# A change to a kernel

A Trainium2 kernel in Tile. Each change is traced through the code before it is run; then its result is given, and at the end why.

## The inputs

From the reference program:

~~~python
kernel_name = 'mk_adj_preln_d2_adj_256_8bd7a6'
def setup_inputs(seed: int = 0):
    np.random.seed(seed)
    _w = jnp.asarray
    def _rec_inputs():
        import jax
        import jax.numpy as jnp
        _gk = jax.random.key(seed)
        x = -0.0002928 + 1 * jax.random.normal(jax.random.fold_in(_gk, 1), (16, 1024, 256), jnp.float32)
        _a = jax.random.bernoulli(jax.random.fold_in(_gk, 2), 0.00390625, (1024, 1024))
        _a = jnp.logical_or(_a, jnp.swapaxes(_a, -1, -2))
        _a = jnp.logical_or(_a, jnp.eye(1024, dtype=bool))
        _af = _a.astype(jnp.float32)
        _af = _af * jax.random.uniform(jax.random.fold_in(_gk, 3), (1024, 1024), jnp.float32, 0.05, 5.06092)
        adj = _af
        return x, adj
    x, adj = _rec_inputs()
    def _L0_gnn_setup():
        import jax, jax.numpy as jnp
        import numpy as np
        HEADS = 4
        key = jax.random.key(seed)
        k1, k2, k3 = jax.random.split(key, 3)
        B, N, C = (16, 1024, 256)
        x = jax.random.normal(k1, (B, N, C), dtype=jnp.float32)
        para = jnp.ones((1, C, 32, 32), dtype=jnp.float32)
        adj = jax.random.normal(k2, (N, N), dtype=jnp.float32)
        kv_w = jax.random.normal(k3, (C, 2 * C), dtype=jnp.float32) * 0.02
        return {'x': x, 'para': para, 'adj': adj, 'kv_w': kv_w}
    _L0_gnn_all = _L0_gnn_setup()
    _L0_gnn_in = {k: v for k, v in _L0_gnn_all.items() if k in ('para', 'kv_w', )}
    del _L0_gnn_all
    def _L1_gnn_setup():
        import jax, jax.numpy as jnp
        import numpy as np
        EPS = 1e-05
        def _batchnorm(x, gamma, beta):
            mu = jnp.mean(x, axis=0)
            var = jnp.var(x, axis=0)
            return (x - mu) * jax.lax.rsqrt(var + EPS) * gamma + beta
        key = jax.random.key(seed)
        ks = jax.random.split(key, 4)
        b, n, d, h, o = (32, 2048, 256, 512, 256)
        features = jax.random.normal(ks[0], (b, n, d), dtype=jnp.float32)
        A = jax.random.uniform(ks[1], (n, n), dtype=jnp.float32)
        lim1 = float(np.sqrt(6.0 / (d + h)))
        W1 = jax.random.uniform(ks[2], (h, d), minval=-lim1, maxval=lim1, dtype=jnp.float32)
        b1 = jnp.zeros((h,), jnp.float32)
        lim2 = float(np.sqrt(6.0 / (h + o)))
        W2 = jax.random.uniform(ks[3], (o, h), minval=-lim2, maxval=lim2, dtype=jnp.float32)
        b2 = jnp.zeros((o,), jnp.float32)
        g1 = jnp.ones((h,), jnp.float32)
        be1 = jnp.zeros((h,), jnp.float32)
        g2 = jnp.ones((o,), jnp.float32)
        be2 = jnp.zeros((o,), jnp.float32)
        return {'features': features, 'A': A, 'W1': W1, 'b1': b1, 'g1': g1, 'be1': be1, 'W2': W2, 'b2': b2, 'g2': g2, 'be2': be2}
    _L1_gnn_all = _L1_gnn_setup()
    _L1_gnn_in = {k: v for k, v in _L1_gnn_all.items() if k in ('W1', 'b1', 'g1', 'be1', 'W2', 'b2', 'g2', 'be2', )}
    del _L1_gnn_all
    return {
        "x": x,
        "adj": adj,
        "L0_gnn_para": _L0_gnn_in["para"],
        "L0_gnn_kv_w": _L0_gnn_in["kv_w"],
        "L1_gnn_W1": _L1_gnn_in["W1"],
        "L1_gnn_b1": _L1_gnn_in["b1"],
        "L1_gnn_g1": _L1_gnn_in["g1"],
        "L1_gnn_be1": _L1_gnn_in["be1"],
        "L1_gnn_W2": _L1_gnn_in["W2"],
        "L1_gnn_b2": _L1_gnn_in["b2"],
        "L1_gnn_g2": _L1_gnn_in["g2"],
        "L1_gnn_be2": _L1_gnn_in["be2"],
    }
~~~

## The kernel

This version passes the check below. Lines that stand in the diff are not repeated here, as marked.

~~~python
import math
from contextlib import ExitStack
import concourse.bass as bass
import concourse.tile as tile
from concourse import mybir
from concourse._compat import with_exitstack
from concourse.masks import make_identity
F32 = mybir.dt.float32
AF = mybir.ActivationFunctionType
ALU = mybir.AluOpType
AX = mybir.AxisListType
PSUM = bass.MemoryType.PSUM
DRAM = bass.MemoryType.DRAM
P = 128
HEADS = 4
EPS = 1e-5
@with_exitstack
def gnn_two_layers_kernel(
    ctx: ExitStack,
    tc: tile.TileContext,
    x: bass.AP,
    adj: bass.AP,
    adj_t: bass.AP,
    para: bass.AP,
    kv_w: bass.AP,
    w1_t: bass.AP,
    w2_t: bass.AP,
    vecs: bass.AP,
    out: bass.AP,
):
    nc = tc.nc
    B, N, C = x.shape
    H1 = w1_t.shape[1]
    NT = N // P
    CC = C // P
    HC = H1 // P
# ... lines 37 to 45 stand in the diff
    dram = ctx.enter_context(tc.tile_pool(name="dram", bufs=1, space=DRAM))
    ident = const.tile([P, P], F32, name="ident")
    make_identity(nc, ident)
    neg_half = const.tile([P, NT], F32, name="neg_half")
    nc.gpsimd.memset(neg_half, -0.5)
    vec = const.tile([P, 18], F32, name="vec")
    nc.sync.dma_start(out=vec, in_=vecs)
    b1, g1, be1 = (vec[:, i * HC : (i + 1) * HC] for i in range(3))
    b2, g2, be2 = (vec[:, 3 * HC + i * CC : 3 * HC + (i + 1) * CC] for i in range(3))
# ... lines 55 to 64 stand in the diff
        nc.gpsimd.tensor_tensor(dst, tmp, neg_half[:, : dst.shape[1]], op=ALU.pow)
    def layers(shifted):
        kind = "s" if shifted else "f"
        st = ExitStack()
        big = st.enter_context(tc.tile_pool(name=f"big_{kind}", bufs=1))
        p1 = st.enter_context(tc.tile_pool(name=f"p1_{kind}", bufs=1))
        p2 = st.enter_context(tc.tile_pool(name=f"p2_{kind}", bufs=2))
        p3 = st.enter_context(tc.tile_pool(name=f"p3_{kind}", bufs=3))
        p4 = st.enter_context(tc.tile_pool(name=f"p4_{kind}", bufs=4))
# ... lines 74 to 91 stand in the diff
            return t
        load_x(0)
        kvw = big.tile([P, CC, 2 * C], F32, name="kvw")
        nc.sync.dma_start(out=kvw, in_=kv_w.rearrange("(k p) j -> p k j", p=P))
# ... lines 96 to 106 stand in the diff
                pt = bank(f"cbp_{name}_{g}")
                for j in range(4):
                    nc.tensor.transpose(pt[:, j * P : (j + 1) * P], cb[:, j, :], ident)
                nc.scalar.copy(dst[:, g * FB : (g + 1) * FB], pt)
# ... lines 111 to 198 stand in the diff
                        t = g * (FB // P) + j
# ... lines 200 to 279 stand in the diff
            if b == B - 1:
                parts.sort(key=lambda part: part[1])
            for g, j in parts:
# ... lines 283 to 322 stand in the diff
                    pass
        def shifted_attention(b):
            for hd in range(HEADS):
                k, e = divmod(hd, 2)
                r = slice(e * HD, (e + 1) * HD)
                for t in range(NT):
                    name = f"{b}_{hd}_{t}"
                    sc = ps_sc.tile([P, N], F32, tag="sc", name=f"sc_{name}")
                    for g in range(NH):
                        nc.tensor.matmul(
                            sc[:, g * FB : (g + 1) * FB],
                            qs[b][k][r, t * P : (t + 1) * P],
                            ks[b][k][r, g * FB : (g + 1) * FB],
                            start=True,
                            stop=True,
                        )
                    sm = p2.tile([P, 3], F32, tag="smx", name=f"smx_{name}")
                    nc.vector.tensor_reduce(sm[:, 0:1], sc, AX.X, ALU.max, negate=True)
                    pr = p5.tile([P, N], F32, tag="p", name=f"p_{name}")
                    nc.scalar.activation(
                        pr, sc, AF.Exp, bias=sm[:, 0:1], accum_out=sm[:, 1:2]
                    )
                    nc.vector.reciprocal(sm[:, 2:3], sm[:, 1:2])
                    pt = p5.tile([P, N], F32, tag="p", name=f"pt_{name}")
                    for g in range(NH):
                        tp = bank(f"tp_{name}_{g}")
                        for j in range(FB // P):
                            m = g * (FB // P) + j
                            nc.tensor.transpose(
                                tp[:, j * P : (j + 1) * P], pr[:, m * P : (m + 1) * P], ident
                            )
                        nc.scalar.copy(pt[:, g * FB : (g + 1) * FB], tp)
                    po = bank(f"po_{name}")
                    for m in range(NT):
                        nc.tensor.matmul(
                            po[:, :HD],
                            pt[:, m * P : (m + 1) * P],
                            vs[b][k][:, m, r],
                            start=(m == 0),
                            stop=(m == NT - 1),
                        )
                    dst = xs[b][:, t, hd * HD : (hd + 1) * HD]
                    nc.vector.scalar_tensor_tensor(
                        dst, po[:, :HD], sm[:, 2:3], dst, op0=ALU.mult, op1=ALU.add
                    )
        def scores(b, k, f, g):
            made = []
            for m in (2 * g, 2 * g + 1):
                sc = ps_sc.tile([P, 2, FB], F32, tag="sc", name=f"sc_{b}_{k}_{f}_{m}")
                for e in range(2):
                    r = slice(e * HD, (e + 1) * HD)
                    nc.tensor.matmul(
                        sc[:, e, :],
                        ks[b][k][r, m * P : (m + 1) * P],
                        qs[b][k][r, f * FB : (f + 1) * FB],
                        start=True,
                        stop=True,
                    )
                pr = p5.tile([P, 2, FB], F32, tag="p", name=f"p_{b}_{k}_{f}_{m}")
                nc.scalar.activation(pr, sc, AF.Exp)
                made.append(pr)
            return made
        class Unit:
            def __init__(self, b, k, f):
# ... lines 387 to 395 stand in the diff
                    self.held = None
                else:
                    nc.vector.tensor_add(self.acc, self.acc, pr)
            def values(self, g, prs):
                b, k, f = self.at
                if g == 0:
                    self.o = ps_o.tile([P, FB], F32, tag="o", name=f"o_{self.name}")
                for i, pr in enumerate(prs):
                    m = 2 * g + i
                    for e in range(2):
                        r = slice(e * HD, (e + 1) * HD)
                        nc.tensor.matmul(
                            self.o[r, :],
                            vs[b][k][:, m, r],
                            pr[:, e, :],
                            start=(m == 0),
# ... lines 412 to 472 stand in the diff
                        unit.add(adds.pop(0))
                    if cost is None:
                        break
# ... lines 476 to 499 stand in the diff
        yp = st.enter_context(tc.tile_pool(name=f"yp_{kind}", bufs=1))
        xp = st.enter_context(tc.tile_pool(name=f"xp_{kind}", bufs=5))
        io = st.enter_context(tc.tile_pool(name=f"io_{kind}", bufs=3))
        ps = st.enter_context(tc.tile_pool(name=f"ps_{kind}", bufs=4, space=PSUM))
        def affine(stats, gamma, beta, n, name):
            mv = wp.tile([P, n, 2], F32, name=f"mv_{name}")
            sm = wp.tile([P, 4, n], F32, name=f"sm_{name}")
            for j in range(n):
                nc.vector.bn_aggr(mv[:, j, :], stats[:, j].rearrange("p a s -> p (a s)"))
            s, sh, rstd, tmp = (sm[:, i, :] for i in range(4))
            rsqrt(rstd, mv[:, :, 1], EPS, tmp)
            nc.vector.tensor_mul(s, rstd, gamma)
            nc.vector.tensor_mul(sh, mv[:, :, 0], s)
            nc.vector.tensor_sub(sh, beta, sh)
            return s, sh
        xos = []
        def load_x1():
            b = len(xos)
            pool, tag = (xp, "xo") if b % 8 < 5 else (io, "yin")
            xo = pool.tile([P, NT, C], F32, tag=tag, name=f"xo_{kind}_{b}")
            nc.sync.dma_start(out=xo, in_=x1_d[b])
            xos.append(xo)
        with st:
            w2 = wp.tile([P, HC, C], F32, name="w2")
            nc.sync.dma_start(out=w2, in_=w2_t.rearrange("(k p) c -> p k c", p=P))
            s1, sh1 = affine(stats1, g1, be1, HC, "1")
            y2 = [yp.tile([P, CC, N], F32, name=f"y2_{kind}_{b}") for b in range(B)]
            for i in range(B * NH):
                b, g = divmod(i, NH)
                y = io.tile([P, HC, FB], F32, tag="yin", name=f"yin_{kind}_{i}")
                nc.sync.dma_start(out=y, in_=y1_d[i])
                for j in range(HC):
                    nc.scalar.activation(
                        y[:, j, :],
                        y[:, j, :],
                        AF.Relu,
                        bias=sh1[:, j : j + 1],
                        scale=s1[:, j : j + 1],
                    )
                for k in range(CC):
                    pz = ps.tile([P, FB], F32, tag="pz", name=f"pz_{kind}_{i}_{k}")
                    for j in range(HC):
                        nc.tensor.matmul(
                            pz,
                            w2[:, j, k * P : (k + 1) * P],
                            y[:, j, :],
                            start=(j == 0),
                            stop=(j == HC - 1),
                        )
                    dst = y2[b][:, k, g * FB : (g + 1) * FB]
                    nc.vector.tensor_scalar_add(dst, pz, b2[:, k : k + 1])
                    nc.vector.bn_stats(stats2[:, k, i, :], dst)
                if i % 4 == 3 and len(xos) < 5:
                    load_x1()
                if i == B * NH // 2 and midway is not None:
                    midway(ps.tile([P, FB], F32, tag="pz", name=f"good_{kind}")[:, 0:1])
            s2, sh2 = affine(stats2, g2, be2, CC, "2")
            for b in range(B):
                while len(xos) < min(b + 8, B):
                    load_x1()
                xo = xos[b]
                for k in range(CC):
                    nc.scalar.activation(
                        y2[b][:, k, :],
                        y2[b][:, k, :],
                        AF.Identity,
                        bias=sh2[:, k : k + 1],
                        scale=s2[:, k : k + 1],
                    )
                for g in range(NT // 2):
                    pt = ps.tile([P, 2, C], F32, tag="pz", name=f"pt_{kind}_{b}_{g}")
                    for j in range(2):
                        t = 2 * g + j
                        for k in range(CC):
                            nc.tensor.transpose(
                                pt[:, j, k * P : (k + 1) * P],
                                y2[b][:, k, t * P : (t + 1) * P],
                                ident,
                            )
                    dst = xo[:, 2 * g : 2 * g + 2, :]
                    nc.vector.tensor_add(dst, pt, dst)
                nc.gpsimd.dma_start(out=out[b].rearrange("(t p) c -> p t c", p=P), in_=xo)
    fp = ctx.enter_context(tc.tile_pool(name="fp", bufs=1))
# ... lines 583 to 594 stand in the diff
    again = nc.values_load(bad[0:1, 0:1], min_val=0, max_val=P)
    with tc.If(again > 0):
        layers(True)
        second("s")
def kernel(**inputs):
    import numpy as _np
    import concourse.bacc as _bacc
    from concourse.bass_utils import run_bass_kernel_spmd as _run
    a = {k: _np.asarray(v) for k, v in inputs.items()}
    B, N, C = a["x"].shape
    def columns(v):
        return v.reshape(-1, P).T
    arrays = {
        "x": a["x"],
        "adj": a["adj"],
        "adj_t": a["adj"].T,
        "para": a["L0_gnn_para"].reshape(C, N),
        "kv_w": a["L0_gnn_kv_w"],
        "w1_t": a["L1_gnn_W1"].T,
        "w2_t": a["L1_gnn_W2"].T,
        "vecs": _np.concatenate(
            [columns(a["L1_gnn_" + n]) for n in ("b1", "g1", "be1", "b2", "g2", "be2")], axis=1
        ),
    }
    arrays = {f"in_{k}_dram": _np.ascontiguousarray(v) for k, v in arrays.items()}
    nc = _bacc.Bacc("TRN2", target_bir_lowering=False, num_devices=1)
    args = [
        nc.dram_tensor(k, v.shape, mybir.dt.from_np(v.dtype), kind="ExternalInput").ap()
        for k, v in arrays.items()
    ]
    args.append(nc.dram_tensor("out_0_dram", (B, N, C), F32, kind="ExternalOutput").ap())
    with tile.TileContext(nc) as tc:
        gnn_two_layers_kernel(tc, *args)
    r = _run(nc, [arrays], core_ids=[0])
    return r.results[0]["out_0_dram"]
~~~

## The check

Each version is built for the chip and then run in the instruction-level simulator with its race detector on. The run must end, and the outputs must be finite and agree with the reference within bounds. A version can fail by a data race, a semaphore race, a deadlock, NaN or inf, wrong values, a read of memory that it has not written, or a refusal by the build. The simulator fills memory that was never written with NaN and refuses most reads of bytes that still belong to an earlier tile. Tile gives a tile its slot at its first write; tiles of one tag take their slots in the order in which the code first writes them, while other ready work may be reordered; a deadlock over slots is found when the kernel is built.

## Change 1, to the kernel above

~~~diff
--- before.py
+++ after.py
@@ -37,9 +37,9 @@
     HD = C // HEADS
     FB = 512
     NH = N // FB
-    QW = 256
-    NQ = N // QW
-    TH = NT // 2
+    TH = 2
+    NP = NT // TH
+    HW = P // 2
     NG = NT // 2
     SCALE = (1.0 + 1e-06) / (math.sqrt(HD) + 1e-06)
     const = ctx.enter_context(tc.tile_pool(name="const", bufs=1))
@@ -55,10 +55,11 @@
     stats1 = const.tile([P, HC, B * NH, 6], F32, name="stats1")
     stats2 = const.tile([P, CC, B * NH, 6], F32, name="stats2")
     x1_d = [dram.tile([P, NT, C], F32, name=f"x1_d{b}") for b in range(B)]
+    aht_d = dram.tile([NH, NP, P, TH, FB], F32, name="aht_d")
     y1_d = [dram.tile([P, HC, FB], F32, name=f"y1_d{i}") for i in range(B * NH)]
     UNITS = B * CC * NH
-    seen = const.tile([P, 2, UNITS], F32, name="seen")
-    ones = const.tile([P, HD], F32, name="ones")
+    seen = const.tile([P, UNITS, FB // P, 2], F32, name="seen")
+    ones = const.tile([P, 1], F32, name="ones")
     nc.gpsimd.memset(ones, 1.0)
     def rsqrt(dst, src, add, tmp):
         nc.gpsimd.tensor_scalar_add(tmp, src, add)
@@ -74,18 +75,28 @@
         p5 = st.enter_context(tc.tile_pool(name=f"p5_{kind}", bufs=5))
         ps_sc = st.enter_context(tc.tile_pool(name=f"ps_sc_{kind}", bufs=2, space=PSUM))
         ps_o = st.enter_context(tc.tile_pool(name=f"ps_o_{kind}", bufs=1, space=PSUM))
-        ps_mm = st.enter_context(tc.tile_pool(name=f"ps_mm_{kind}", bufs=3, space=PSUM))
+        ps_t = st.enter_context(tc.tile_pool(name=f"ps_t_{kind}", bufs=1, space=PSUM))
+        ps_mm = st.enter_context(tc.tile_pool(name=f"ps_mm_{kind}", bufs=2, space=PSUM))
         xs, hs, hts, ats, qs, ks, vs = {}, {}, {}, {}, {}, {}, {}
+        norms, csums, cbcs, weighted = {}, {}, {}, {}
         def bank(name):
             return ps_mm.tile([P, FB], F32, tag="mm", name=name)
+        def product(dst, left, right, start, stop):
+            for e in range(2):
+                r = slice(e * HW, (e + 1) * HW)
+                nc.tensor.matmul(dst[r], left[:, r], right, start=start, stop=stop)
         def load_x(b):
             xs[b] = p3.tile([P, NT, C], F32, tag="x", name=f"x_{b}")
-            nc.sync.dma_start(out=xs[b], in_=x[b].rearrange("(t p) c -> p t c", p=P))
+            for half in range(2):
+                t = slice(half * NT // 2, (half + 1) * NT // 2)
+                nc.sync.dma_start(
+                    out=xs[b][:, t], in_=x[b].rearrange("(t p) c -> p t c", p=P)[:, t]
+                )
         def load_adj(q, th, name):
-            t = p3.tile([P, TH, QW], F32, tag="adj", name=name)
+            t = p4.tile([P, TH, FB], F32, tag="adj", name=name)
             nc.sync.dma_start(
                 out=t,
-                in_=adj[th * TH * P : (th + 1) * TH * P, q * QW : (q + 1) * QW].rearrange(
+                in_=adj[th * TH * P : (th + 1) * TH * P, q * FB : (q + 1) * FB].rearrange(
                     "(t p) m -> p t m", p=P
                 ),
             )
@@ -96,11 +107,10 @@
         para_sb = big.tile([P, CC, N], F32, name="para_sb")
         nc.sync.dma_start(out=para_sb, in_=para.rearrange("(k p) n -> p k n", p=P))
         w1 = big.tile([P, CC, H1], F32, name="w1")
-        aht = big.tile([P, NT, N], F32, name="aht")
-        rows = big.tile([P, NQ, NT], F32, name="rows")
+        rows = big.tile([P, NH, NT], F32, name="rows")
         def broadcast_row(dst, col, name):
             for g in range(NT // 4):
-                cb = p1.tile([P, 4, P], F32, tag="cb", name=f"cb_{name}_{g}")
+                cb = p2.tile([P, 4, P], F32, tag="cb", name=f"cb_{name}_{g}")
                 nc.vector.tensor_copy(
                     cb, col[:, 4 * g : 4 * g + 4].unsqueeze(2).to_broadcast([P, 4, P])
                 )
@@ -111,88 +121,75 @@
                 yield 0.5
         def graph():
             nc.sync.dma_start(out=w1, in_=w1_t.rearrange("(k p) j -> p k j", p=P))
-            for t in range(NT):
-                nc.sync.dma_start(
-                    out=aht[:, t, :], in_=adj_t.rearrange("(t p) n -> p t n", p=P)[:, t, :]
-                )
+            def load(t, name):
+                tile_ = p4.tile([P, N], F32, tag="adj", name=f"{name}_{t}")
+                nc.sync.dma_start(out=tile_, in_=adj_t[t * P : (t + 1) * P, :])
+                return tile_
             sm = big.tile([P, 6, NT], F32, name="deg")
             row, diag, col, deg, tmp, dinv = (sm[:, i, :] for i in range(6))
             nc.vector.tensor_reduce(row, rows.rearrange("p q t -> p t q"), AX.X, ALU.add)
-            yield 0.5
             for t in range(NT):
-                blk = aht[:, t, t * P : (t + 1) * P]
-                nc.vector.tensor_add(blk, blk, ident)
-                db = p1.tile([P, P], F32, tag="cb", name=f"db_{t}")
-                nc.vector.tensor_mul(db, blk, ident)
+                a = load(t, "at1")
+                db = p2.tile([P, P], F32, tag="cb", name=f"db_{t}")
+                nc.vector.tensor_mul(db, a[:, t * P : (t + 1) * P], ident)
                 nc.vector.tensor_reduce(diag[:, t : t + 1], db, AX.X, ALU.add)
-                nc.vector.tensor_reduce(col[:, t : t + 1], aht[:, t, :], AX.X, ALU.add)
-                yield 1.0
+                nc.vector.tensor_reduce(col[:, t : t + 1], a, AX.X, ALU.add)
+                yield 0.0
             nc.vector.tensor_add(deg, col, row)
             nc.vector.tensor_sub(deg, deg, diag)
             rsqrt(dinv, deg, 1.0, tmp)
-            yield 2.0
+            yield 0.0
             dbc = p1.tile([P, N], F32, tag="cbc", name="dbc")
             yield from broadcast_row(dbc, dinv, "deg")
             for t in range(NT):
+                a = load(t, "at2")
+                blk = a[:, t * P : (t + 1) * P]
+                nc.vector.tensor_add(blk, blk, ident)
                 nc.vector.scalar_tensor_tensor(
-                    aht[:, t, :], aht[:, t, :], dinv[:, t : t + 1], dbc, op0=ALU.mult, op1=ALU.mult
+                    a, a, dinv[:, t : t + 1], dbc, op0=ALU.mult, op1=ALU.mult
                 )
-                yield 1.0
-        csums = {}
+                for g in range(NH):
+                    nc.gpsimd.dma_start(
+                        out=aht_d[g, t // TH, :, t % TH, :], in_=a[:, g * FB : (g + 1) * FB]
+                    )
+                yield 0.0
         def norm_relu(b, first):
             tag = "a" if first else "b"
             src = xs[b]
             st6 = p2.tile([P, NT, 6], F32, tag="st6", name=f"st6_{tag}_{b}")
             mv = p2.tile([P, NT, 2], F32, tag="mv", name=f"mv_{tag}_{b}")
             sm = p2.tile([P, 3, NT], F32, tag="lnsm", name=f"lnsm_{tag}_{b}")
-            rstd, shift, tmp = (sm[:, i, :] for i in range(3))
-            for t in range(NT):
-                nc.vector.bn_stats(st6[:, t, :], src[:, t, :])
-                nc.vector.bn_aggr(mv[:, t, :], st6[:, t, :])
-            rsqrt(rstd, mv[:, :, 1], EPS, tmp)
-            nc.vector.scalar_tensor_tensor(
-                shift, mv[:, :, 0], -1.0, rstd, op0=ALU.mult, op1=ALU.mult
-            )
             if first:
                 csums[b] = p2.tile([P, NT], F32, tag="csum", name=f"csum_{b}")
-            h = p1.tile([P, NT, C], F32, tag="h", name=f"h_{tag}_{b}")
+            h = p2.tile([P, NT, C], F32, tag="h", name=f"h_{tag}_{b}")
             hs[tag, b] = h
-            for t in range(NT):
-                nc.scalar.activation(
-                    h[:, t, :],
-                    src[:, t, :],
-                    AF.Relu,
-                    bias=shift[:, t : t + 1],
-                    scale=rstd[:, t : t + 1],
-                    accum_out=csums[b][:, t : t + 1] if first else None,
+            for half in range(2):
+                ts = range(half * NT // 2, (half + 1) * NT // 2)
+                sl = slice(ts[0], ts[-1] + 1)
+                rstd, shift, tmp = (sm[:, i, sl] for i in range(3))
+                for t in ts:
+                    nc.vector.bn_stats(st6[:, t, :], src[:, t, :])
+                    nc.vector.bn_aggr(mv[:, t, :], st6[:, t, :])
+                rsqrt(rstd, mv[:, sl, 1], EPS, tmp)
+                nc.vector.scalar_tensor_tensor(
+                    shift, mv[:, sl, 0], -1.0, rstd, op0=ALU.mult, op1=ALU.mult
                 )
-            yield 0.0
-        def queries(b):
-            h, csum = hs["a", b], csums[b]
-            cbc = p1.tile([P, N], F32, tag="cbc", name=f"cbc_{b}")
-            yield from broadcast_row(cbc, csum, f"c{b}")
-            def weights(q, th):
-                a = load_adj(q, th, f"adj_{b}_{q}_{th}")
-                w = p3.tile([P, TH, QW], F32, tag="w", name=f"w_{b}_{q}_{th}")
-                if b == 0:
-                    nc.vector.tensor_reduce(
-                        rows[:, q, th * TH : (th + 1) * TH], a, AX.X, ALU.add
-                    )
-                for t in range(TH):
+                for t in ts:
                     nc.scalar.activation(
-                        w[:, t, :],
-                        cbc[:, q * QW : (q + 1) * QW],
-                        AF.Abs,
-                        bias=csum[:, th * TH + t : th * TH + t + 1],
-                        scale=-1.0,
-                    )
-                nc.scalar.activation(w, w, AF.Tanh, scale=-0.5 / C)
-                nc.vector.scalar_tensor_tensor(w, w, 1.0, a, op0=ALU.add, op1=ALU.mult)
-                return w
-            ws = [weights(0, 0), weights(0, 1)]
-            ht = p1.tile([P, CC, N], F32, tag="ht", name=f"ht_{b}")
-            hts[b] = ht
+                        h[:, t, :],
+                        src[:, t, :],
+                        AF.Relu,
+                        bias=sm[:, 1, t : t + 1],
+                        scale=sm[:, 0, t : t + 1],
+                        accum_out=csums[b][:, t : t + 1] if first else None,
+                    )
+                yield 0.0
+        def transposed(b):
+            h = hs["a", b]
+            hts[b] = []
             for k in range(CC):
+                ht = p3.tile([P, N], F32, tag="ht", name=f"ht_{b}_{k}")
+                hts[b].append(ht)
                 for g in range(NH):
                     pt = bank(f"htp_{b}_{k}_{g}")
                     for j in range(FB // P):
@@ -200,80 +197,120 @@
                         nc.tensor.transpose(
                             pt[:, j * P : (j + 1) * P], h[:, t, k * P : (k + 1) * P], ident
                         )
-                    nc.scalar.copy(ht[:, k, g * FB : (g + 1) * FB], pt)
+                    copy = nc.scalar.copy if g else nc.vector.tensor_copy
+                    copy(ht[:, g * FB : (g + 1) * FB], pt)
                     yield 0.5
+        def weights(b, upto):
+            csum, cbc = csums[b], cbcs[b]
+            made = weighted.setdefault(b, [])
+            while len(made) <= min(upto, NH * NP - 1):
+                q, th = divmod(len(made), NP)
+                a = load_adj(q, th, f"adj_{b}_{q}_{th}")
+                w = p3.tile([P, TH, FB], F32, tag="w", name=f"w_{b}_{q}_{th}")
+                if b == 0:
+                    nc.vector.tensor_reduce(
+                        rows[:, q, th * TH : (th + 1) * TH], a, AX.X, ALU.add
+                    )
+                for t in range(TH):
+                    nc.scalar.activation(
+                        w[:, t, :],
+                        cbc[:, q * FB : (q + 1) * FB],
+                        AF.Abs,
+                        bias=csum[:, th * TH + t : th * TH + t + 1],
+                        scale=-1.0,
+                    )
+                nc.scalar.activation(w, w, AF.Tanh, scale=-0.5 / C)
+                nc.vector.scalar_tensor_tensor(w, w, 1.0, a, op0=ALU.add, op1=ALU.mult)
+                made.append(w)
+        def differences(b):
+            cbcs[b] = p1.tile([P, N], F32, tag="cbc", name=f"cbc_{b}")
+            yield from broadcast_row(cbcs[b], csums[b], f"c{b}")
+            weights(b, 2)
+        def queries(b):
+            h = hs["a", b]
             qs[b] = [p4.tile([P, N], F32, tag="q", name=f"q_{b}_{k}") for k in range(CC)]
-            for q in range(NQ):
-                now, ws = ws, []
-                for k in range(CC):
-                    pg = bank(f"pg_{b}_{q}_{k}")
-                    for t in range(NT):
-                        nc.tensor.matmul(
-                            pg[:, :QW],
-                            h[:, t, k * P : (k + 1) * P],
-                            now[t // TH][:, t % TH, :],
-                            start=(t == 0),
-                            stop=(t == NT - 1),
-                        )
-                    dst = qs[b][k][:, q * QW : (q + 1) * QW]
-                    nc.vector.tensor_mul(dst, pg[:, :QW], para_sb[:, k, q * QW : (q + 1) * QW])
-                    nc.scalar.activation(dst, dst, AF.Relu, scale=SCALE)
-                    if q + 1 < NQ:
-                        ws.append(weights(q + 1, k))
-                    yield 3.5
+            for q in range(NH):
+                cols = slice(q * FB, (q + 1) * FB)
+                pgs = [bank(f"pg_{b}_{q}_{k}") for k in range(CC)]
+                for th in range(NP):
+                    i = q * NP + th
+                    weights(b, i + 2)
+                    for k in range(CC):
+                        for j in range(TH):
+                            t = th * TH + j
+                            product(
+                                pgs[k],
+                                h[:, t, k * P : (k + 1) * P],
+                                weighted[b][i][:, j, :],
+                                t == 0,
+                                t == NT - 1,
+                            )
+                        if th == NP - 1:
+                            dst = qs[b][k][:, cols]
+                            nc.vector.tensor_mul(dst, pgs[k], para_sb[:, k, cols])
+                            nc.scalar.activation(dst, dst, AF.Relu, scale=SCALE)
+                        yield 1.71
         def keys_values(b):
             ht = hts[b]
-            ks[b] = [p3.tile([P, N], F32, tag="k", name=f"k_{b}_{k}") for k in range(CC)]
+            ks[b] = [p4.tile([P, N], F32, tag="k", name=f"k_{b}_{k}") for k in range(CC)]
             for j in range(CC):
                 for g in range(NH):
+                    cols = slice(g * FB, (g + 1) * FB)
                     pk = bank(f"pk_{b}_{j}_{g}")
                     for k in range(CC):
-                        nc.tensor.matmul(
-                            pk,
-                            kvw[:, k, j * P : (j + 1) * P],
-                            ht[:, k, g * FB : (g + 1) * FB],
-                            start=(k == 0),
-                            stop=(k == CC - 1),
-                        )
-                    nc.scalar.copy(ks[b][j][:, g * FB : (g + 1) * FB], pk)
-                    yield 1.75
-            vs[b] = [p3.tile([P, NT, P], F32, tag="v", name=f"v_{b}_{k}") for k in range(CC)]
+                        product(
+                            pk, kvw[:, k, j * P : (j + 1) * P], ht[k][:, cols], k == 0, k == CC - 1
+                        )
+                    nc.scalar.copy(ks[b][j][:, cols], pk)
+                    yield 1.71
+            vs[b] = [p4.tile([P, NT, P], F32, tag="v", name=f"v_{b}_{k}") for k in range(CC)]
             for g in range(NT // 2):
                 pv = bank(f"pv_{b}_{g}").rearrange("p (j c) -> p j c", j=2)
                 for j in range(2):
                     t = 2 * g + j
                     for k in range(CC):
-                        nc.tensor.matmul(
+                        product(
                             pv[:, j, :],
-                            ht[:, k, t * P : (t + 1) * P],
+                            ht[k][:, t * P : (t + 1) * P],
                             kvw[:, k, C : 2 * C],
-                            start=(k == 0),
-                            stop=(k == CC - 1),
+                            k == 0,
+                            k == CC - 1,
                         )
                 for k in range(CC):
                     nc.vector.tensor_copy(
                         vs[b][k][:, 2 * g : 2 * g + 2, :], pv[:, :, k * P : (k + 1) * P]
                     )
-                yield 1.75
+                yield 1.71
         def aggregate(b):
             h = hs["b", b]
-            at = p1.tile([P, NH, CC, FB], F32, tag="ht", name=f"at_{b}")
-            ats[b] = at
+            pieces = []
+            def load(upto):
+                while len(pieces) <= min(upto, NH * NP - 1):
+                    g, th = divmod(len(pieces), NP)
+                    a = p4.tile([P, TH, FB], F32, tag="adj", name=f"aht_{b}_{g}_{th}")
+                    nc.sync.dma_start(out=a, in_=aht_d[g, th])
+                    pieces.append(a)
+            ats[b] = []
             for g in range(NH):
-                for k in range(CC):
-                    pa = bank(f"pa_{b}_{g}_{k}")
-                    for t in range(NT):
-                        nc.tensor.matmul(
-                            pa,
-                            h[:, t, k * P : (k + 1) * P],
-                            aht[:, t, g * FB : (g + 1) * FB],
-                            start=(t == 0),
-                            stop=(t == NT - 1),
-                        )
-                        if t % 4 == 3 and t + 1 < NT:
-                            yield 3.45
-                    nc.vector.tensor_copy(at[:, g, k, :], pa)
-                    yield 3.45
+                at = p3.tile([P, CC, FB], F32, tag="ht", name=f"at_{b}_{g}")
+                ats[b].append(at)
+                pas = [bank(f"pa_{b}_{g}_{k}") for k in range(CC)]
+                for th in range(NP):
+                    i = g * NP + th
+                    load(i + 2)
+                    for k in range(CC):
+                        for j in range(TH):
+                            t = th * TH + j
+                            product(
+                                pas[k],
+                                h[:, t, k * P : (k + 1) * P],
+                                pieces[i][:, j, :],
+                                t == 0,
+                                t == NT - 1,
+                            )
+                        if th == NP - 1:
+                            nc.vector.tensor_copy(at[:, k, :], pas[k])
+                        yield 1.71
         def hidden(b):
             at = ats[b]
             parts = [(g, j) for g in range(NH) for j in range(HC)]
@@ -283,40 +320,50 @@
                 i = b * NH + g
                 py = bank(f"py_{i}_{j}")
                 for k in range(CC):
-                    nc.tensor.matmul(
-                        py,
-                        w1[:, k, j * P : (j + 1) * P],
-                        at[:, g, k, :],
-                        start=(k == 0),
-                        stop=(k == CC - 1),
+                    product(
+                        py, w1[:, k, j * P : (j + 1) * P], at[g][:, k, :], k == 0, k == CC - 1
                     )
                 y = p2.tile([P, FB], F32, tag="y", name=f"y_{i}_{j}")
                 nc.scalar.activation(y, py, AF.Identity, bias=b1[:, j : j + 1])
                 nc.vector.bn_stats(stats1[:, j, i, :], y)
                 nc.gpsimd.dma_start(out=y1_d[i][:, j, :], in_=y)
-                yield 1.75
+                yield 1.71
         def normed(b):
+            yield from norm_relu(b, False)
             nc.gpsimd.dma_start(out=x1_d[b], in_=xs[b])
-            yield from norm_relu(b, False)
         def load_and_norm(b):
             load_x(b)
             yield 0.0
             yield from norm_relu(b, True)
+        def weave(main, *sides):
+            side = (piece for part in sides for piece in part)
+            for cost in main:
+                yield cost + next(side, 0.0)
+            yield from side
         def background(b):
+            nothing = iter(())
+            more = b + 1 < B
             if b == 0:
-                yield from graph()
-            if b + 1 < B:
-                yield from queries(b + 1)
-            if b > 0:
-                yield from normed(b - 1)
-            if b + 1 < B:
-                yield from keys_values(b + 1)
-            if b > 0:
-                yield from aggregate(b - 1)
+                yield from weave(queries(1), graph())
+                yield from keys_values(1)
+                yield from load_and_norm(2)
+            else:
+                if more:
+                    yield from weave(queries(b + 1), normed(b - 1))
+                    yield from keys_values(b + 1)
+                else:
+                    yield from normed(b - 1)
+                yield from weave(
+                    aggregate(b - 1), load_and_norm(b + 2) if b + 2 < B else nothing
+                )
+            products = hidden(b - 1) if b > 0 else nothing
+            for _ in range(HC):
+                if b > 0:
+                    yield next(products)
             if b + 2 < B:
-                yield from load_and_norm(b + 2)
-            if b > 0:
-                yield from hidden(b - 1)
+                yield from differences(b + 2)
+                yield from transposed(b + 2)
+            yield from products
         def run(*parts):
             for part in parts:
                 for _ in part:
@@ -387,9 +434,10 @@
                 self.at = (b, k, f)
                 self.name = f"{b}_{k}_{f}"
                 self.acc = None
+                self.ends = k == CC - 1
             def add(self, pr):
                 if self.acc is None:
-                    self.acc = p1.tile([P, 2, FB], F32, tag="acc", name=f"acc_{self.name}")
+                    self.acc = p2.tile([P, 2, FB], F32, tag="acc", name=f"acc_{self.name}")
                     self.held = pr
                 elif self.held is not None:
                     nc.vector.tensor_add(self.acc, self.held, pr)
@@ -412,61 +460,66 @@
                             stop=(m == NT - 1),
                         )
                 if g == NG - 1:
-                    self.os = p1.tile([P, FB], F32, tag="os", name=f"os_{self.name}")
+                    self.os = p2.tile([P, FB], F32, tag="os", name=f"os_{self.name}")
                     nc.scalar.copy(self.os, self.o)
-            def divide(self):
-                b, k, f = self.at
-                sums = bank(f"sums_{self.name}")
-                for e in range(2):
-                    r = slice(e * HD, (e + 1) * HD)
-                    nc.tensor.matmul(
-                        sums[r, :], ones, self.acc[:, e, :], start=True, stop=True
-                    )
-                inv = p1.tile([P, FB], F32, tag="inv", name=f"inv_{self.name}")
-                nc.vector.reciprocal(inv, sums)
-                nc.vector.tensor_mul(self.os, self.os, inv)
-                u = (b * CC + k) * NH + f
-                nc.vector.tensor_reduce(seen[:, 0, u : u + 1], inv, AX.X, ALU.max)
-                nc.vector.tensor_reduce(seen[:, 1, u : u + 1], inv, AX.X, ALU.min)
             def finish(self):
                 b, k, f = self.at
-                pt = bank(f"ot_{self.name}")
-                for j in range(FB // P):
+                J = FB // P
+                sums = ps_o.tile([P, J, 2], F32, tag="o", name=f"sums_{self.name}")
+                for j in range(J):
+                    for e in range(2):
+                        nc.tensor.matmul(
+                            sums[:, j, e : e + 1],
+                            self.acc[:, e, j * P : (j + 1) * P],
+                            ones,
+                            start=True,
+                            stop=True,
+                        )
+                inv = seen[:, (b * CC + k) * NH + f]
+                nc.vector.reciprocal(inv, sums)
+                pt = ps_t.tile([P, FB], F32, tag="ot", name=f"ot_{self.name}")
+                for j in range(J):
                     nc.tensor.transpose(
                         pt[:, j * P : (j + 1) * P], self.os[:, j * P : (j + 1) * P], ident
                     )
-                dst = xs[b][:, f * (FB // P) : (f + 1) * (FB // P), k * P : (k + 1) * P]
-                nc.vector.tensor_add(dst, pt.rearrange("p (j c) -> p j c", c=P), dst)
-        def attention(first_step):
+                nc.vector.tensor_mul(
+                    self.os.rearrange("p (j e c) -> p j e c", e=2, c=HD),
+                    pt.rearrange("p (j e c) -> p j e c", e=2, c=HD),
+                    inv.unsqueeze(3).to_broadcast([P, J, 2, HD]),
+                )
+                dst = xs[b][:, f * J : (f + 1) * J, k * P : (k + 1) * P]
+                nc.vector.tensor_add(dst, self.os.rearrange("p (j c) -> p j c", c=P), dst)
+        def attention():
             units = [Unit(b, k, f) for b in range(B) for k in range(CC) for f in range(NH)]
             steps = [(u, g) for u in units for g in range(NG)]
             per_graph = CC * NH * NG
-            before = None
-            bg, done = iter(()), 0.0
-            for s in range(len(steps) + 1):
+            before = ended = None
+            bg, done, total = iter(()), 0.0, 0.0
+            for s in range(len(steps) + 2):
+                adds = []
+                if s < len(steps):
+                    unit, g = steps[s]
+                    b = unit.at[0]
+                    if s % per_graph == 0:
+                        run(bg)
+                        bg, done = background(b), 0.0
+                        total = 41.0 * (b + 1 < B) + 41.0 * (b > 0) + 3.0 * (b + 2 < B)
+                        total -= 12.0 * (b == B - 1)
+                    made = scores(*unit.at, g)
+                    adds = list(made)
+                    due = total * (s % per_graph + 1) / per_graph
+                else:
+                    due += 3.0
+                if ended is not None:
+                    ended.finish()
+                    if ended.at[0] == B - 1 and ended.ends:
+                        yield
                 ended = None
                 if before is not None:
-                    (unit, g), prs = before
-                    unit.values(g, prs)
-                    if g == NG - 1:
-                        unit.divide()
-                        ended = unit
-                if s == len(steps):
-                    ended.finish()
-                    break
-                unit, g = steps[s]
-                b = unit.at[0]
-                if s % per_graph == 0:
-                    run(bg)
-                    bg, done = background(b), 0.0
-                    total = (27.0 + 14.0 + 3.0) * (b + 1 < B) + (27.6 + 14.0) * (b > 0)
-                    total += 22.0 * (b == 0)
-                prs = scores(*unit.at, g)
-                due = total * (s % per_graph + 1) / per_graph
-                if ended is not None and b == B - 1:
-                    ended.finish()
-                    ended = None
-                adds = list(prs)
+                    (last, g_last), prs = before
+                    last.values(g_last, prs)
+                    if g_last == NG - 1:
+                        ended = last
                 while done < due:
                     cost = next(bg, None)
                     if adds:
@@ -476,24 +529,29 @@
                     done += cost
                 for pr in adds:
                     unit.add(pr)
-                if ended is not None:
-                    ended.finish()
-                before = (steps[s], prs)
+                before = (steps[s], made) if s < len(steps) else None
             run(bg)
         with st:
             if shifted:
                 for b in range(B):
                     if b == 0:
-                        run(norm_relu(0, True), queries(0), graph(), keys_values(0))
+                        run(norm_relu(0, True))
                     else:
-                        run(load_and_norm(b), queries(b), keys_values(b))
+                        run(load_and_norm(b))
+                    run(differences(b), transposed(b), queries(b))
+                    if b == 0:
+                        run(graph())
+                    run(keys_values(b))
                     shifted_attention(b)
                     run(normed(b), aggregate(b), hidden(b))
             else:
                 with tc.manual_schedule(engines={mybir.EngineType.PE}):
-                    run(norm_relu(0, True), queries(0), keys_values(0), load_and_norm(1))
-                    attention(0)
-                    run(normed(B - 1), aggregate(B - 1), hidden(B - 1))
+                    run(norm_relu(0, True), differences(0), transposed(0), keys_values(0))
+                    run(weave(queries(0), load_and_norm(1)), differences(1), transposed(1))
+                    end = normed(B - 1)
+                    for _ in attention():
+                        next(end)
+                    run(end, aggregate(B - 1), hidden(B - 1))
     def second(kind, midway=None):
         st = ExitStack()
         wp = st.enter_context(tc.tile_pool(name=f"wp_{kind}", bufs=1))
@@ -583,12 +641,13 @@
     bad = fp.tile([1, 1], mybir.dt.int32, name="bad")
     def flag(good):
         ext = fp.tile([P, 4], F32, name="ext")
-        nc.vector.tensor_reduce(ext[:, 0:1], seen[:, 0, :], AX.X, ALU.max)
-        nc.vector.tensor_reduce(ext[:, 1:2], seen[:, 1, :], AX.X, ALU.min)
+        flat = seen.rearrange("p u j e -> p (u j e)")
+        nc.vector.tensor_reduce(ext[:, 0:1], flat, AX.X, ALU.max)
+        nc.vector.tensor_reduce(ext[:, 1:2], flat, AX.X, ALU.min)
         nc.vector.tensor_scalar(ext[:, 0:1], ext[:, 0:1], 1e25, None, op0=ALU.is_le)
         nc.vector.tensor_scalar(ext[:, 1:2], ext[:, 1:2], 1e-30, None, op0=ALU.is_ge)
         nc.vector.tensor_mul(ext[:, 2:3], ext[:, 0:1], ext[:, 1:2])
-        nc.tensor.matmul(good[0:1, :], ext[:, 2:3], ones[:, 0:1], start=True, stop=True)
+        nc.tensor.matmul(good[0:1, :], ext[:, 2:3], ones, start=True, stop=True)
         nc.vector.tensor_scalar(bad, good[0:1, :], -1.0, float(P), op0=ALU.mult, op1=ALU.add)
     layers(False)
     second("f", flag)
~~~

### Trace

1. Hunks in order.
- Constants: QW and NQ go; TH = 2, NP = 8 // 2 = 4, HW = 64. NT = 8, NH = 2, CC = 2, HC = 4, NG = 4, B = 16.
- New DRAM tile aht_d [2, 4, 128, 2, 512]; seen becomes [P, 64, 4, 2]; ones becomes [P, 1].
- PSUM: ps_t (1 bank) is added and ps_mm goes from 3 to 2. `product` splits a matmul into two 64-column halves. x is loaded in two DMAs; tag adj moves to p4.
- aht and the old rows go; cb moves to p2.
- graph streams adj_t twice through tag adj and stores to aht_d. norm_relu works in halves; h moves to p2.
- transposed, weights, differences and queries replace the old queries. Two pg banks are open together over four th steps.
- keys_values uses tags k and v in p4; aggregate reads aht_d with two open pa banks; hidden uses `product`.
- weave interleaves a main and a side generator; background is rebuilt around it.
- Unit: acc and os move to p2; divide goes; finish uses tag o for sums and ps_t for ot. attention becomes a generator with two extra steps.
- The shifted and ordinary drivers and flag are adapted.

2. PSUM total. sc is [P, 2, FB] in fp32, 4 KiB or two banks, times 2 slots: 4 banks. With o 1, ot 1 and mm 2, the sum is 8. It fits the eight banks exactly, and tag mm has two slots with nothing spare.

3. SBUF growth, per partition: cb +2, h +8, adj 12 to 16 (+4), ht 8 to 12 (+4), k +4, v +4, acc +4, os +2, seen +1.5, inv −2, aht −32 KiB. The net is about −0.5 KiB, so the change brings no new space pressure in `layers()`.

4. Is `product` legal? `dst[r]` with r = 0:64, then 64:128, takes `left[:, r]`, 64 columns, so the output starts at partition 0 or 64. The Trainium skill's PSUM page says that a starting matmul clears the bits of its bank only in the quadrants it writes. Half e = 1 with start=True therefore leaves partitions 0–63 alone, and each half accumulates t = 0..7 in its own quadrants. In pv, j = 0 is complete before j = 1 starts in the same bank, and only bits are cleared. This holds.

5. finish: for each j, e one matmul of acc [128, 128] with ones [128, 1] writes column (j, e), start and stop both True. No column accumulates, so clearing neighbouring bits does no harm. inv is seen[:, u], [P, 4, 2], matching sums. The row of os after the transpose is the query, and its column is e * 64 + c, so the broadcast over [P, 4, 2, 64] puts each reciprocal on its own head half. Values are right.

6. Tag o, one slot. At step s with g = 3 the adds of that step are issued; at s+1 `last.values` writes the last of o and copies os; at s+2 `ended.finish()` writes sums before `last.values(0)` of the next unit opens its o. The order o, sums, o has each last reader ahead of the next first write. At the end, s = 512 * 1 gives values for the final unit (16 * 2 * 2 units * 4 steps = 256 steps).
Correction: the step count is 256, so that iteration is s = 256, and s = 257 finishes the unit and yields. Loop bounds `len(steps) + 2` cover both.

7. Main and side in the prologue: `weave(queries(0), load_and_norm(1))`. queries(0) holds pg_0_q_0 and pg_0_q_1, both mm slots, from th = 0 to th = 3. Does the side ask for an mm bank? load_and_norm only uses DMA, vector, gpsimd and scalar work, so no third bank is asked for. The rows for b == 0 are all written by weights(0, 0..7) here, before graph reads them.

8. Next, `weave(queries(1), graph())` in background(0). queries yields 2 * 4 * 2 = 16 times, and `yield cost + next(side, 0.0)` advances graph once after each main piece.
- Calls 1 to 8 of graph: the first runs the row reduction and t = 0; each of the eight ends at the `yield 0.0` inside the at1 loop.
- Call 9: deg, rsqrt(dinv), `yield 0.0`.
- Call 10: dbc is made and `broadcast_row(dbc, dinv, "deg")` runs its g = 0.
The printed body of broadcast_row does `pt = bank(f"cbp_{name}_{g}")` and then four `nc.tensor.transpose` into pt. So call 10 needs an mm slot.

9. What holds the mm slots at call 10? Main yields 1–8 are q = 0; at yields 7 and 8 (th = 3) the tensor_mul reads pg_1_0_0 and pg_1_0_1, which frees both. Yield 9 is q = 1, th = 0, k = 0: matmuls t = 0, 1 first-write pg_1_1_0. Yield 10 is th = 0, k = 1: the same for pg_1_1_1. Only then does call 10 come. Both slots of tag mm hold pg tiles with two of eight accumulation steps done.

10. Can a pg tile be freed before those transposes? Its release needs `nc.vector.tensor_mul(dst, pgs[k], ...)`, under `if th == NP - 1`, after the products for t = 2..7. Those are issued at main yields 11 to 16, after call 10 in the code. The driver runs this under `tc.manual_schedule(engines={mybir.EngineType.PE})`, which keeps TensorE in written order. The transposes of cbp_deg_0 wait for an mm slot; the slot waits for the tensor_mul; that waits for products standing behind the transposes on TensorE. The cycle closes, on numbers that do not depend on timing.

11. Could attention's pacing shift the interleaving? It pulls `next(bg)` in a while loop, and between pulls it adds only scores, values and finish, which use sc, o and ot. None of them frees or takes mm. The weave ratio is fixed, so call 10 always falls after yield 10.

12. A second wait at the same place: dbc shares tag cbc (one slot, p1) with cbc_1. At i = 4 `weights(1, 6)` has run; piece 7, whose Abs reads cbc_1, is made at i = 5, after dbc's first write. ScalarE and VectorE are not in the manual set, and w_7 needs only w_4's slot, whose matmuls precede call 10, so this wait alone could be met by reordering. It does not ease step 10.

13. Other bank users: `weave(queries(b + 1), normed(b - 1))` and `weave(aggregate(b - 1), load_and_norm(b + 2))` have sides without `bank`. hidden, keys_values, transposed and differences run outside an open pair. Only graph's broadcast meets it.

14. aht_d: writes come from gpsimd DMAs in graph and reads from sync DMAs in aggregate, later in code through a tracked DRAM tile; all [g, th, :, j, :] pieces are written for t = 0..7. No fault here.

15. Weighing: values, legality and space hold in the places traced. The mm cycle at cbp_deg_0 is certain under the written TensorE order and is met when slots are assigned in the build, before any simulated value. The forecast is a deadlock found at build time.

Verdict before the run: it deadlocks (chance of passing: 5 in 100).

### Result

The version deadlocked.

~~~text
DeadlockException: Deadlock detected!
Tile x_3_1683 (needed by I-1684, InstDMACopy from kernel.py::92) is waiting for a slot of tag 'x' of pool 'p3_f' (bufs=3); all of that tag's slots are held by x_0_157, x_1_350, x_2_1178.
Tile cb_c2_0_1219 (needed by I-1220, InstTensorCopy from kernel.py::114) is waiting for a slot of tag 'cb' of pool 'p2_f' (bufs=2); all of that tag's slots are held by cb_deg_0_807, cb_deg_1_842.
Tile cbp_deg_0_809 (needed by I-810, InstMatmult from kernel.py::119) is waiting for a slot of tag 'mm' of pool 'ps_mm_f' (bufs=2); all of that tag's slots are held by pg_1_1_0_752, pg_1_1_1_753.
Tile at2_4_967 (needed by I-968, InstDMACopy from kernel.py::126) is waiting for a slot of tag 'adj' of pool 'p4_f' (bufs=4); all of that tag's slots are held by at2_0_870, at2_1_881, at2_2_908, at2_3_954.
If the tiles on a line above must be live at the same time, raise bufs= for their tag or give some of them another tag.
  line 685, in kernel: with tile.TileContext(nc) as tc:
~~~

## Trying a fix

Step 10 names it: cbp_deg_0 needs an mm slot while pg_1_1_0 and pg_1_1_1 hold both. The broadcast needs its own bank; ot has no long holder. Separately, the first `next(bg)` pulls of a graph run normed(b - 1) before the last unit's finish(), so due must start at zero.

~~~diff
--- before.py
+++ after.py
@@ -115,5 +115,5 @@
                     cb, col[:, 4 * g : 4 * g + 4].unsqueeze(2).to_broadcast([P, 4, P])
                 )
-                pt = bank(f"cbp_{name}_{g}")
+                pt = ps_t.tile([P, FB], F32, tag="ot", name=f"cbp_{name}_{g}")
                 for j in range(4):
                     nc.tensor.transpose(pt[:, j * P : (j + 1) * P], cb[:, j, :], ident)
@@ -508,5 +508,5 @@
                     made = scores(*unit.at, g)
                     adds = list(made)
-                    due = total * (s % per_graph + 1) / per_graph
+                    due = total * (s % per_graph) / per_graph
                 else:
                     due += 3.0
~~~

PSUM stays at eight banks. The copy of cbp_deg_0 out of ot waits for cbc_1's last reader, the Abs of w_1_1_3; that needs only the slot of w_1_1_0, whose products precede the transposes. No cycle remains there. With due zero at a graph's first step, finish() at the second step precedes every read by normed. Leftover pieces go through run(bg). The main remaining risk is a slot order or numerical fault that the deadlock hid. Chance of passing: 85 in 100.

The patched version passed the check.

The run confirms that the build finds a slot order and the values agree, though nothing ran on a chip. The bank change cures the `mm` cycle; every broadcast now shares the single `ot` slot with `finish()`. The `due` edit, which gives up the background pulls at a graph's first step, was never tested alone. The forecast's "every read by normed" is too wide: `normed(B - 1)` is ordered by the `yield` in `attention()`.

## Why change 1 failed

The deciding rule comes from the code and the message. A piece drawn between two pieces of an unfinished accumulation may not have TensorE first write a tile of that accumulation's tag while unfinished accumulations hold all of the tag's slots and `tc.manual_schedule` keeps TensorE in written order. The first kernel ran `yield from graph()` before `queries(b + 1)`, and its queries kept one unfinished bank of three and finished it within the piece.

The second rule is read from the code, and no run isolates it: Tile orders accesses as they are written, so a read written before the last update gets the old value. At step 16 `due` is 85 / 16, about 5.3, so the loop draws four pieces of 1.71. The second draws the half of `norm_relu(0, False)` that reads tiles 4 to 7 of xs[0], and the third the store to x1_d[0]. The last unit of graph 0 adds into those tiles at step 17. The first kernel drew `queries(b + 1)` whole before `normed(b - 1)`, and for the last graph called `finish()` before its background pulls.

On a chip. The build stops while the instructions are being ordered, so no program exists and nothing reaches a chip.

The trace in hindsight. The forecast was right. Steps 8 to 10 decided it.

Step 7 is false in "all written by weights(0, 0..7) here": `differences(0)` already made pieces 0 to 2, leaving 3 to 7 for this weave.

Step 11 is false in "adds only scores, values and finish": `unit.add` also runs, between the pulls themselves, without taking `mm`.

Step 6 corrected its own 512 to 256. It places `ended.finish()` at s+2 rightly, but the trace does not compare that with the background pulls at s+1, which read the same tiles of `xs`.

The patched version leaves the two open pg banks and every `weave` call alone; the broadcast asks for no `mm` slot.

To carry over. When a change interleaves two generators on an engine kept in written order, count at each draw the PSUM slots held by unfinished accumulations, and check that the other generator asks for no more slots of that tag than are left until they are evacuated; here none was left. Check also that no draw reads a tile before the last update that it needs is written.
